# Decoder layer with causal top-32 attention, gated experts and quantised FFN

A Trainium2 kernel in raw Bass, and a series of changes to it. Each change is traced through the code, then its result is given.

The layer runs over 8 units of two sequences, and each unit has four attention tiles of eight heads. Scores go into `ps_s` in blocks of 16 queries, the scalar engine copies them out and takes exponentials, the vector engine marks the top 32 keys and masks the probabilities, and the tensor engine transposes them and multiplies by `v_sb`. The rest of a unit is the output projection, layer norms, an expert mixture and a quantised feed-forward step; `k` and `v` of later units are computed ahead into rings of six slots. Each engine walks its own part of `SCHEDULE`, and explicit semaphores that count units, tiles or rounds order the engines against each other.

## The inputs

The reference program's inputs, by name, type and shape:

~~~text
x: float32 [16, 128, 256]
ctx_512: float32 [16, 128, 128]
itok_BxS2xS_0_7: int32 [16, 128, 128]
L0_attn_Wq: float32 [256, 256]
L0_attn_bq: float32 [256]
L0_attn_Wk: float32 [256, 256]
L0_attn_bk: float32 [256]
L0_attn_Wv: float32 [256, 256]
L0_attn_bv: float32 [256]
L0_attn_Wo: float32 [256, 256]
L0_attn_bo: float32 [256]
L0_xattn_proj_in: float32 [8, 512, 256]
L0_xattn_proj_out: float32 [8, 256, 512]
L0_ffn_weight: float32 [256, 256]
~~~

## The kernel

This version passes the check below. Parts that the changes do not touch are left out, as marked.

~~~python
from contextlib import ExitStack
import concourse.bass as bass
from concourse import mybir
ALU = mybir.AluOpType
ACT = mybir.ActivationFunctionType
AX_X = mybir.AxisListType.X
F32 = mybir.dt.float32
BF16 = mybir.dt.bfloat16
F16 = mybir.dt.float16
I32 = mybir.dt.int32
P = 128
BATCH, SEQ, D = 16, 128, 256
HEADS = 16
DH = D // HEADS
TOPK = 32
EXPERTS, HIDDEN = 8, 512
CD = D // P
CH = HIDDEN // P
UB = 2
UT = UB * SEQ
UNITS = BATCH // UB
HG = P // DH
GROUPS = HEADS // HG
TILES = UB * GROUPS
QB = P // HG
BLOCKS = SEQ // QB
FREE_BLOCKS = TOPK // QB
HALF = BLOCKS // 2
STRIP = 32
STRIPS = [slice(i, i + STRIP) for i in range(0, P, STRIP)]
SH = STRIP // DH
VW = DH + 1
SCALE = DH ** -0.5
EPS = 1e-5
MASKED = -1e30
TAKEN = -3e38
ROUND = 1.5 * 2.0 ** 23
QPOS, QNEG = 7, 8
RING_STEPS = 2 * EXPERTS
STAGED = 2
RING = 6
EXPONENT = 1 << 23
def keys(j):
    return QB * (j + 1)
def pitch(half):
    return QB * (HALF * (half + 1) - 1)
def score_at(j):
    half, i = divmod(j, HALF)
    return (HI_FROM if half else 0) + pitch(half) * i
def prob_at(j):
    return 64 * j if j < HALF else 64 * HALF + P * (j - HALF)
P_COLS = prob_at(BLOCKS)
SEL_FROM = prob_at(FREE_BLOCKS)
HI_FROM = pitch(0) * (HALF - 1) + keys(HALF - 1)
S_COLS = HI_FROM + pitch(1) * (HALF - 1) + keys(BLOCKS - 1)
LO_FROM = 512 - HI_FROM
ROUNDS = TOPK // 8
STAGES = 2 * ROUNDS - 1
SEL_GROUP = (BLOCKS - FREE_BLOCKS) // 2
SEL_STEPS = 2 * STAGES
def expert_steps():
    steps = [("L1", 0, 0), ("L1", 0, 1)]
    for e in range(1, EXPERTS):
        steps += [("L1", e, 0), ("L2", e - 1, 0), ("L1", e, 1), ("L2", e - 1, 1)]
    return steps + [("L2", EXPERTS - 1, 0), ("L2", EXPERTS - 1, 1)]
SLOTS = 4 * EXPERTS
STEADY = {
    "shift0": 1.25, "shift1": 0, "shift2": 1.75, "shift3": -1, "scores": -6.5, "copy_scores": -6.25, "exp": 5.5,
    "select": 2, "pace": 0.75, "keep": 7.25, "turn_probs": 8.5, "copy_probs": 6.75, "turn_probs2": 9.25,
    "copy_probs2": 9.5, "attend": 12.25, "normalise": 13.25, "load_xt": -12.5, "q": -13.5, "copy_q": -12.75,
    "spread_q": -11.5, "k": 24, "copy_k": -14.5, "v": 10, "copy_v": 34.5, "load_x": 16, "load_ctx": 33.25,
    "x_plus_bo": 15.75, "gate_sums": 30, "turn_o": 37, "copy_ot": 36.5, "out_proj": 38.75, "ln1_stats": 39.5,
    "rstd1": 38.75, "ln1_apply": 42, "turn_x1": 41.75, "x1t_high": 42, "x1t_low": 43, "gate_scale": 46.5,
    "experts": 44, "relu": 0, "h_low": 0, "gate_out": 0.5, "gated_add": 0.5, "ln2_stats": 77, "rstd2": 77.5,
    "ln2_apply": 79.75, "turn_x2": 80.5, "x2t_high": 78, "x2t_low": 80.75, "hadamard": 81, "quantise": 82.5,
    "to_q4": 84.25, "turn_q4": 86.75, "copy_q4t": 86.5, "ffn": 88.75, "ffn_scale": 88.5, "ffn_residual": 90,
    "ln3_stats": 98.5, "rstd3": 97.25, "ln3_apply": 100.5, "store": 112.5,
}
FIRST = STEADY | {
    "shift0": 2.5, "shift1": 1.25, "shift2": 0.5, "shift3": -0.25, "scores": -3, "copy_scores": -1.75, "select": 3,
    "copy_probs": 9, "k": -5.75, "x_plus_bo": 24.5, "gate_sums": 31.5, "experts": 42.5, "relu": 0.5, "gate_out": 1.5,
    "h_low": -3.5, "rstd1": 37.75, "copy_v": 5.75, "v": -4.25, "pace": 0.875, "rstd3": 98, "gated_add": 1,
    "turn_o": 36.5, "exp": 6.25, "copy_q4t": 84.5, "copy_k": -5.25, "x2t_high": 78.25, "normalise": 12.5,
    "quantise": 83.5, "load_xt": 3.5, "store": 124, "gate_scale": 48.75, "x1t_low": 42.5, "x2t_low": 82,
    "turn_q4": 86, "ln2_apply": 81.75, "ln2_stats": 76, "load_x": 20.25, "rstd2": 77, "copy_probs2": 9.75,
    "hadamard": 80.75, "copy_ot": 35.25, "spread_q": -14.5, "q": -16.5, "ffn_residual": 89.75, "copy_q": -9.75,
    "load_ctx": 29.25, "ln3_stats": 97, "ffn": 88, "ln1_apply": 41.75,
}
SECOND = STEADY | {
# ... lines 90 to 97 left out
LAST = STEADY | {
# ... lines 99 to 106 left out
PREP_SLOTS = 6.0
PREP = {
# ... lines 109 to 111 left out
AHEAD = {
    "load_xa": 6.25, "k": -0.25, "copy_k": -0.25, "v": 0.75, "copy_v": 1.25, "at1": 10, "at2": 13.75, "at3": 17.5,
    "at4": 24.5, "at5": 43.5, "at6": 55, "at7": 117.75,
}
TILE_STEPS = (("pe", "scores"), ("act", "copy_scores"), ("act", "exp"), ("dve", "keep"), ("pe", "attend"),
              ("dve", "normalise"))
UNIT_STEPS = (
    ("sp", "load_xt"), ("pe", "q"), ("act", "copy_q"), ("pe", "k"), ("act", "copy_k"), ("pe", "v"), ("act", "copy_v"),
    ("sp", "load_ctx"), ("sp", "load_x"), ("pool", "x_plus_bo"), ("pe", "turn_o"), ("act", "copy_ot"),
    ("pe", "out_proj"), ("dve", "ln1_stats"), ("pool", "rstd1"), ("dve", "ln1_apply"), ("pe", "turn_x1"),
    ("act", "x1t_high"), ("dve", "x1t_low"), ("dve", "gate_scale"),
    ("dve", "ln2_stats"), ("pool", "rstd2"), ("dve", "ln2_apply"), ("pe", "turn_x2"), ("act", "x2t_high"),
    ("dve", "x2t_low"), ("pe", "hadamard"), ("dve", "quantise"), ("act", "to_q4"), ("pe", "turn_q4"),
    ("act", "copy_q4t"), ("pe", "ffn"), ("dve", "ffn_scale"), ("pool", "ffn_residual"), ("dve", "ln3_stats"),
    ("pool", "rstd3"), ("dve", "ln3_apply"), ("sp", "store"),
)
AHEAD_STEPS = (("sp", "load_xa"), ("pe", "k"), ("act", "copy_k"), ("pe", "v"), ("act", "copy_v"))
PREP_STEPS = (("sp", "load_w"), ("act", "w_squares"), ("pe", "w_sum"), ("dve", "w_scale"), ("act", "w_high"),
              ("pool", "w1_low"), ("pool", "w2_low"))
def build_schedule():
    placed = []
    def put(slot, engine, name, v, *args):
        placed.append((slot, (engine, name, v, args)))
# ... lines 135 to 174 left out
SCHEDULE = build_schedule()
def decoder_layer(nc, x, xt, ctx_w, itok, wqt, bq, wkt, bk, wvt, bv, wot, bo, w1t, w2t, ffnt,
                  c_ident, c_hadamard, c_causal, c_heads, out):
    with ExitStack() as stack:
        def sb(name, shape, dt=F32):
            return stack.enter_context(nc.sbuf_tensor(name, shape, dt))
        def sem(name):
            return stack.enter_context(nc.semaphore(name))
        def bank(name):
            return stack.enter_context(nc.psum_tensor(name, [P, 512], F32))
# ... lines 185 to 206 left out
        minus_half = sb("minus_half", [P, UB])
        xt_sb, xa_sb = sb("xt_sb", [P, CD, UT]), sb("xa_sb", [P, CD, UT])
        qt_sb = sb("qt_sb", [P, GROUPS, UT])
        kt_sb = sb("kt_sb", [P, RING, GROUPS, UT])
        q_spread = sb("q_spread", [P, TILES, BLOCKS, SH, QB])
        v_sb = sb("v_sb", [P, RING, UB * HEADS, VW])
        s_sb = sb("s_sb", [P, 2, S_COLS])
        top8 = sb("top8", [P, 2, BLOCKS, 8])
        next8 = sb("next8", [P, BLOCKS, 8])
        neg_max = sb("neg_max", [P, 2, BLOCKS])
        taken = sb("taken", [P, P_COLS])
        p_sb = sb("p_sb", [P, 2, P_COLS])
        pt_sb = sb("pt_sb", [P, 2, HG, BLOCKS, QB])
        rsum = sb("rsum", [P, HG])
        o_sb = sb("o_sb", [P, UB, D])
        ot_sb = sb("ot_sb", [P, CD, UT])
        x_sb = sb("x_sb", [P, UB, D])
        xb_sb = sb("xb_sb", [P, UB, D])
        t1 = sb("t1", [P, UB, D])
        t3 = sb("t3", [P, UB, D])
        stats = sb("stats", [P, 3, UB, 6])
        meanvar = sb("meanvar", [P, 3, UB, 2])
        var_eps = sb("var_eps", [P, 3, UB])
        rstd = sb("rstd", [P, 3, UB])
        x1 = sb("x1", [P, UB, D])
        x1t_hi, x1t_lo = sb("x1t_hi", [P, CD, UT], F16), sb("x1t_lo", [P, CD, UT], F16)
        x2 = sb("x2", [P, UB, D])
        x2t_hi, x2t_lo = sb("x2t_hi", [P, CD, UT], F16), sb("x2t_lo", [P, CD, UT], F16)
        out_sb = sb("out_sb", [P, UB, D])
        had_sb, ffn_sb = out_sb, x2
        ctx_sb = sb("ctx_sb", [P, UB, SEQ])
# ... lines 238 to 254 left out
        ps_s = stack.enter_context(nc.psum_tensor("ps_s", [P, 1024], F32))
# ... lines 256 to 260 left out
        s_const, s_qk, s_vo, s_ffnw = sem("s_const"), sem("s_qk"), sem("s_vo"), sem("s_ffnw")
        w_loaded = [sem(f"w_loaded{i}") for i in range(STAGED)]
        w_squared, w_summed, w_step, w_high_ready, w1_low_step, w2_low_step, w2_low_ready, w_undo_step, had_cast = (
            sem(n) for n in ("w_squared", "w_summed", "w_step", "w_high_ready", "w1_low_step", "w2_low_step",
                             "w2_low_ready",
                             "w_undo_step", "had_cast"))
        s_xt, s_xa, s_x, s_ctx, s_store = sem("xt_loaded"), sem("xa_loaded"), sem("x_loaded"), sem("ctx_loaded"), sem("out_stored")
        zeroed, pool_const, cast_done, ffn_prep, ffn_abs, ffn_sum = (
            sem("zeroed"), sem("pool_const"), sem("cast_done"), sem("ffn_prep"), sem("ffn_abs"), sem("ffn_sum"))
        q_ready, k_ready, v_ready, s_ready, pt_ready, pv_ready = (
            sem(n) for n in ("q_ready", "k_ready", "v_ready", "s_ready", "pt_ready", "pv_ready"))
        ot_ready, y_ready, x1t_ready, l1_done, l2_done = (
            sem(n) for n in ("ot_ready", "y_ready", "x1t_ready", "l1_done", "l2_done"))
# ... lines 274 to 287 left out
            sem("dve_held"), sem("pool_held"), sem("act_held"), sem("pe_held"))
        s_zeroed = sem("s_zeroed")
        quant_step, inv_ready, f_scaled = sem("quant_step"), sem("inv_ready"), sem("f_scaled")
        spread_ready, xb_ready, h_low_done = sem("spread_ready"), sem("xb_ready"), sem("h_low_done")
        eps_added = [sem(f"eps_added{i}") for i in range(3)]
        rstd_ready = [sem(f"rstd_ready{i}") for i in range(3)]
        MISC = {
            "q": (q_copied, 1, lambda k: 1), "k": (k_copied, 1, lambda k: 1), "v": (v_copied, 1, lambda k: 1),
            "attend": (o_ready, TILES, lambda k: k + 1), "turn_o": (ot_copied, 1, lambda k: 1),
            "out_proj": (t1_ready, 1, lambda k: 1), "turn_x1": (x1t_low, 1, lambda k: 1),
            "turn_x2": (x2t_low, 1, lambda k: 1),
            "hadamard": (quant_step, 4, lambda k: 3), "turn_q4": (q4t_copied, 1, lambda k: 1),
            "ffn": (f_scaled, 1, lambda k: 1),
        }
        def walk(engine, step, eng):
            for e, name, v, args in SCHEDULE:
                if e == engine:
                    step(name, v, *args)
        def wait(eng, s, value):
            if value > 0:
                eng.wait_ge(s, value)
        block = stack.enter_context(nc.Block())
        @block.sync
        def _(sp):
            def rows(a):
                return a.rearrange("(c p) n -> p c n", p=P)
            def load_xt(v):
                wait(sp, q_ready, v)
                if v == 1:
                    sp.wait_ge(k_ready, 1)
                    sp.wait_ge(v_ready, 1)
                sp.dma_start(xt_sb[:, :, :], rows(xt)[:, :, v * UT:(v + 1) * UT]).then_inc(s_xt, 16)
            def step(name, v, *args):
                if name == "load_xt":
                    if v > 0:
                        load_xt(v)
                elif name == "load_xa":
                    wait(sp, k_ready, v if v > 1 else 0)
                    wait(sp, v_ready, v if v > 1 else 0)
                    sp.dma_start(xa_sb[:, :, :], rows(xt)[:, :, v * UT:(v + 1) * UT]).then_inc(s_xa, 16)
                elif name == "load_x":
                    wait(sp, xb_ready, v)
                    sp.dma_start(x_sb[:, :, :], x.rearrange("b s d -> s b d")[:, v * UB:(v + 1) * UB, :])\
                        .then_inc(s_x, 16)
                elif name == "load_ctx":
                    wait(sp, gate_summed, UB * v)
                    sp.dma_start(ctx_sb[:, :, :], ctx_w.rearrange("b s k -> s b k")[:, v * UB:(v + 1) * UB, :])\
                        .then_inc(s_ctx, 16)
                    sp.dma_start(itok_sb[:, :, :], itok.rearrange("b s k -> s b k")[:, v * UB:(v + 1) * UB, :])\
                        .then_inc(s_ctx, 16)
                elif name == "load_w":
                    e, = args
                    wait(sp, w1_low_ready, e - STAGED + 1)
                    wait(sp, w2_low_ready, e - STAGED + 1)
                    sp.dma_start(w1_raw[:, e % STAGED, :, :], rows(w1t[e])).then_inc(w_loaded[e % STAGED], 16)
                    sp.dma_start(w2_raw[:, e % STAGED, :, :], rows(w2t[e])).then_inc(w_loaded[e % STAGED], 16)
                elif name == "store":
                    sp.wait_ge(out_ready, v + 1)
                    sp.dma_start(out.rearrange("b s d -> s b d")[:, v * UB:(v + 1) * UB, :], out_sb[:, :, :])\
                        .then_inc(s_store, 16)
# ... lines 348 to 361 left out
        CONSTS = 5 * 16
        @block.gpsimd
        def _(pool):
# ... lines 365 to 369 left out
            def step(name, v, *args):
                if name == "spread_q":
                    k, = args
                    b, g = divmod(k, GROUPS)
                    pool.wait_ge(q_copied, v + 1)
                    wait(pool, s_ready, TILES * (v - 1) + k + 1)
                    q_in = qt_sb[:, g, b * SEQ:(b + 1) * SEQ].rearrange("p (j a q) -> p j a q", a=1, q=QB)
                    nc.gpsimd.tensor_tensor(
                        q_spread[:, k, :, :, :], q_in.broadcast_to([P, BLOCKS, SH, QB]),
                        head_mask[:, :].rearrange("p (a h c) -> p a h c", a=1, c=1).broadcast_to([P, BLOCKS, SH, QB]),
                        ALU.mult).then_inc(spread_ready, 1)
                elif name == "x_plus_bo":
                    pool.wait_ge(s_x, 16 * (v + 1))
                    if v == 0:
                        pool.wait_ge(s_vo, 64)
                    wait(pool, t1_ready, v)
                    for b in range(UB):
                        last = nc.gpsimd.tensor_tensor(xb_sb[:, b, :], x_sb[:, b, :], bo_sb[:, :], ALU.add)
                    last.then_inc(xb_ready, 1)
                elif name == "h_low":
                    e, z = args
                    i = RING_STEPS * v + 2 * e + z
                    pool.wait_ge(relu_done, 2 * i + 2)
                    wait(pool, l2_done, RING_STEPS * v + 2 * e - 2)
                    nc.gpsimd.tensor_tensor(h_lo[:, e % 2, 2 * z:2 * z + 2, :], h_raw[:, z, :, :],
                                            h_hi[:, e % 2, 2 * z:2 * z + 2, :], ALU.subtract)\
                        .then_inc(h_low_done, 1)
                elif name in ("w1_low", "w2_low"):
                    e, = args
                    i, raw, hi, lo, step_done, ready = (
                        (0, w1_raw, w1_hi, w1_lo, w1_low_step, w1_low_ready) if name == "w1_low" else
                        (1, w2_raw, w2_hi, w2_lo, w2_low_step, w2_low_ready))
                    pool.wait_ge(w_high_ready, 2 * e + i + 1)
                    nc.gpsimd.tensor_scalar(raw[:, e % STAGED, :, :], raw[:, e % STAGED, :, :],
                                            w_pow[:, e, i:i + 1], 1.0, ALU.mult, ALU.mult).then_inc(step_done, 1)
                    pool.wait_ge(step_done, e + 1)
                    nc.gpsimd.tensor_tensor(lo[:, e, :, :], raw[:, e % STAGED, :, :], hi[:, e, :, :],
                                            ALU.subtract).then_inc(ready, 1)
                elif name == "gated_add":
                    e, = args
                    pool.wait_ge(go_done, EXPERTS * v + e + 1)
                    prev = x1 if e == 0 else acc
                    wait(pool, acc_done, EXPERTS * v + e)
                    if e == 0:
                        wait(pool, x2_ready, v)
                    nc.gpsimd.tensor_tensor(acc[:, :, :], go_sb[:, e % 2, :, :], prev[:, :, :], ALU.add)\
                        .then_inc(acc_done, 1)
                elif name == "ffn_residual":
                    pool.wait_ge(f_scaled, v + 1)
                    wait(pool, out_ready, v)
                    nc.gpsimd.tensor_tensor(t3[:, :, :], f_sb[:, :, :], x2[:, :, :], ALU.add).then_inc(t3_ready, 1)
                elif name in ("rstd1", "rstd2", "rstd3"):
                    i = int(name[-1]) - 1
                    pool.wait_ge(stat_step[i], 2 * (v + 1))
                    pool.sem_inc(pool_held, 1)
                    nc.gpsimd.tensor_scalar(var_eps[:, i, :], meanvar[:, i, :, 1], EPS, None, ALU.add)\
                        .then_inc(eps_added[i], 1)
                    pool.wait_ge(eps_added[i], v + 1)
                    nc.gpsimd.tensor_tensor(rstd[:, i, :], var_eps[:, i, :], minus_half[:, :], ALU.pow)\
                        .then_inc(rstd_ready[i], 1)
            walk("pool", step, pool)
        @block.scalar
        def _(act):
            act.wait_ge(s_const, CONSTS)
            act.activation(ident_h[:, :], ident[:, :], ACT.Copy)
            act.activation(causal_h[:, :], causal[:, :], ACT.Copy).then_inc(cast_done, 1)
            def step(name, v, *args):
                n = TILES * v + args[0] if name in ("exp", "copy_scores", "copy_probs") else None
                if name == "copy_q":
                    act.wait_ge(q_ready, v + 1)
                    wait(act, spread_ready, TILES * v)
                    for g in range(GROUPS):
                        last = act.activation(qt_sb[:, g, :], ps_misc[:, g * UT:(g + 1) * UT], ACT.Identity,
                                              bias=bq_sb[:, g:g + 1])
                    last.then_inc(q_copied, 1)
                elif name == "copy_k":
                    act.wait_ge(k_ready, v + 1)
                    wait(act, s_ready, TILES * (v - RING + 1))
                    for g in range(GROUPS):
                        last = act.activation(kt_sb[:, v % RING, g, :], ps_misc[:, g * UT:(g + 1) * UT], ACT.Identity,
                                              bias=bk_sb[:, g:g + 1])
                    last.then_inc(k_copied, 1)
                elif name == "copy_v":
                    act.wait_ge(v_ready, v + 1)
                    wait(act, pv_ready, TILES * (v - RING + 1))
                    act.activation(v_sb[:, v % RING, :, 0:DH], ps_misc[:, :].rearrange("p (h d) -> p h d", d=DH),
                                   ACT.Copy).then_inc(v_copied, 1)
                elif name == "copy_scores":
                    k, = args
                    wait(act, p_ready, n - 1)
                    act.wait_ge(s_ready, n + 1)
                    act.activation(s_sb[:, k % 2, :], ps_s[:, LO_FROM:LO_FROM + S_COLS], ACT.Copy).then_inc(s_copied, 1)
                elif name == "exp":
                    k, = args
                    act.wait_ge(max_ready, n + 1)
                    act.sem_inc(act_held, 1)
                    act.activation(neg_max[:, k % 2, :], top8[:, k % 2, :, 0], ACT.Copy, scale=-SCALE)\
                        .then_inc(nmax_ready, 1)
                    act.wait_ge(nmax_ready, n + 1)
                    wait(act, pt_ready, 2 * n - 2)
                    if n < TILES * UNITS - 1:
                        act.wait_ge(s_copied, n + 2)
                    for j in range(BLOCKS):
                        m, at = QB * (j + 1), prob_at(j)
                        dst = p_sb[:, k % 2, at:at + m] if j < FREE_BLOCKS else ps_e[:, at - SEL_FROM:at - SEL_FROM + m]
                        last = act.activation(dst, s_sb[:, k % 2, score_at(j):score_at(j) + m], ACT.Exp,
                                              bias=neg_max[:, k % 2, j:j + 1], scale=SCALE)
                    last.then_inc(e_ready, 1)
                elif name == "copy_probs":
                    k, half = args
                    rows = P if half else P // 2
                    act.wait_ge(pt_ready, 2 * n + half + 1)
                    wait(act, pv_ready, n - 1)
                    act.activation(
                        pt_sb[0:rows, k % 2, :, HALF * half:HALF * (half + 1), :].rearrange("p h j q -> p j h q"),
                        ps_pt[0:rows, :].rearrange("p (j h q) -> p j h q", h=HG, q=QB), ACT.Copy)\
                        .then_inc(pt_copied, 1)
                elif name == "copy_ot":
                    act.wait_ge(ot_ready, v + 1)
                    if v == 0:
                        act.wait_ge(s_vo, 64)
                    for c in range(CD):
                        last = act.activation(ot_sb[:, c, :], ps_misc[:, c * UT:(c + 1) * UT], ACT.Identity,
                                              bias=bv_sb[:, c:c + 1])
                    last.then_inc(ot_copied, 1)
                elif name in ("x1t_high", "x2t_high"):
                    ready, dst, done = ((x1t_ready, x1t_hi, x1t_high) if name == "x1t_high"
                                        else (x2t_ready, x2t_hi, x2t_high))
                    act.wait_ge(ready, v + 1)
                    act.activation(dst[:, :, :], ps_misc[:, :].rearrange("p (c t) -> p c t", c=CD), ACT.Copy)\
                        .then_inc(done, 1)
# ... lines 501 to 522 left out
                elif name == "ffn_abs":
                    act.wait_ge(s_ffnw, 32)
                    act.activation(tmp_a[:, :, :], ffn_sb[:, :, :], ACT.Abs).then_inc(ffn_abs, 1)
                    act.activation(had_h[:, :, :], had_sb[:, :, :], ACT.Copy).then_inc(had_cast, 1)
                elif name == "w_squares":
                    e, = args
# ... lines 529 to 549 left out
        def _(pe):
            misc_before = [None]
            def take_misc(name, v, k=0):
                if misc_before[0] is not None:
                    s, per_unit, count, v0, k0 = misc_before[0]
                    pe.wait_ge(s, v0 * per_unit + count(k0))
                misc_before[0] = (*MISC[name], v, k)
            def project(w, x_in, ready):
                for g in range(GROUPS):
                    for c in range(CD):
                        last = pe.matmul(ps_misc[:, g * UT:(g + 1) * UT], w[:, c, g * P:(g + 1) * P],
                                         x_in[:, c, :], start=c == 0, stop=c == CD - 1)
                last.then_inc(ready, 1)
            def wait_for_x(v):
                if v == 0:
                    pe.wait_ge(s_xt, 16)
                else:
                    pe.wait_ge(s_xa, 16 * v)
                return xt_sb if v == 0 else xa_sb
            def rows_by(lhs_parts, rhs, ready):
                terms = [(lhs, c) for c in range(CD) for lhs in lhs_parts]
                for b in range(UB):
                    for n, (lhs, c) in enumerate(terms):
                        last = pe.matmul(ps_misc[:, b * D:(b + 1) * D], lhs[:, c, b * SEQ:(b + 1) * SEQ],
                                         rhs[:, c, :], start=n == 0, stop=n == len(terms) - 1)
                last.then_inc(ready, 1)
            def turn(src, idn, ready, dst):
                for c in range(CD):
                    for b in range(UB):
                        last = pe.transpose(dst[:, c * UT + b * SEQ:c * UT + (b + 1) * SEQ],
                                            src[:, b, c * P:(c + 1) * P], idn[:, :])
                last.then_inc(ready, 1)
            def step(name, v, *args):
                if name in MISC:
                    take_misc(name, v, *args)
                if name == "q":
                    pe.wait_ge(s_xt, 16 * (v + 1))
                    project(wq_sb, xt_sb, q_ready)
                elif name == "k":
# ... lines 589 to 599 left out
                elif name == "scores":
# ... lines 601 to 606 left out
                    pe.wait_ge(k_copied, v + 1)
                    wait(pe, p_ready, n - 1)
                    wait(pe, s_copied, n)
                    wait(pe, s_zeroed, 1)
                    pe.sem_inc(pe_held, 1)
# ... lines 612 to 616 left out
                                pe.matmul(ps_s[STRIPS[s ^ half], to:to + keys(j)],
                                          q_spread[at, k, j, :, :].rearrange("p h q -> p (h q)"),
                                          kt_sb[at, v % RING, g, b * SEQ:b * SEQ + keys(j)], start=i == 0, stop=True,
                                          skip_group_check=True)
                    for half in range(2):
                        to, step_by = LO_FROM + score_at(HALF * half) + keys(HALF * half), pitch(half) + QB
                        for s, at in enumerate(STRIPS):
                            own = ps_s[STRIPS[s ^ half], to - step_by:to + (HALF - 1) * step_by]\
                                .rearrange("p (i c) -> p i c", i=HALF)
                            last = pe.matmul(own[:, :, step_by - QB:step_by], ident_h[at, at],
                                             causal_h[at, :].rearrange("p (i c) -> p i c", i=HALF),
                                             start=False, stop=True, skip_group_check=True)
                    last.then_inc(s_ready, 1)
                elif name == "turn_probs":
                    k, half = args
                    n = TILES * v + k
                    pe.wait_ge(p_ready, n + 1)
                    wait(pe, pt_copied, 2 * n + half)
                    for i in range(HALF):
                        at = prob_at(HALF * half + i)
                        last = pe.transpose(ps_pt[:, i * P:(i + 1) * P], p_sb[:, k % 2, at:at + P], ident[:, :])
                    last.then_inc(pt_ready, 1)
                elif name == "attend":
                    k, = args
                    n = TILES * v + k
                    b, g = divmod(k, GROUPS)
                    pe.wait_ge(pt_copied, 2 * n + 2)
                    pe.wait_ge(v_copied, v + 1)
                    for h in range(HG):
                        for s, rows in enumerate(STRIPS):
                            last = pe.matmul(ps_misc[rows, h * VW:(h + 1) * VW],
                                             pt_sb[:, k % 2, h ^ SH * (s // 2), 2 * s:2 * s + 2, :]
                                             .rearrange("p j q -> p (j q)"),
                                             v_sb[:, v % RING, b * HEADS + g * HG + h, :], start=True, stop=True)
                    last.then_inc(pv_ready, 1)
                elif name == "turn_o":
                    pe.wait_ge(o_ready, TILES * (v + 1))
                    turn(o_sb, ident, ot_ready, ps_misc)
                elif name == "out_proj":
                    pe.wait_ge(ot_copied, v + 1)
# ... lines 657 to 717 left out
        def _(dve):
            V = nc.vector
            def layernorm_stats(i, src, v):
                for b in range(UB):
                    last = V.bn_stats(stats[:, i, b, :], src[:, b, :])
                last.then_inc(stat_step[i], 1)
                dve.wait_ge(stat_step[i], 2 * v + 1)
                dve.sem_inc(dve_held, 1)
                for b in range(UB):
                    last = V.bn_aggr(meanvar[:, i, b, :], stats[:, i, b, :])
                last.then_inc(stat_step[i], 1)
            def layernorm_apply(i, dst, src, v, ready):
                dve.wait_ge(rstd_ready[i], v + 1)
                dve.sem_inc(dve_held, 1)
                for b in range(UB):
                    last = V.tensor_scalar(dst[:, b, :], src[:, b, :], meanvar[:, i, b, 0:1], rstd[:, i, b:b + 1],
                                           ALU.subtract, ALU.mult)
                last.then_inc(ready, 1)
            def step(name, v, *args):
                if name == "first_max":
                    k, = args
                    n = TILES * v + k
                    dve.wait_ge(s_copied, n + 1)
                    wait(dve, e_ready, n - 1)
                    dve.sem_inc(dve_held, 1)
# ... lines 743 to 746 left out
                elif name == "select":
                    k, r = args
                    n = TILES * v + k
                    if r == 0:
                        dve.wait_ge(max_ready, n + 1)
                        wait(dve, p_ready, n)
                    for i, j in enumerate(range(FREE_BLOCKS, BLOCKS)):
                        m = QB * (j + 1)
                        t = taken[:, prob_at(j):prob_at(j) + m]
                        if r > 0 and i % SEL_GROUP == 0:
                            dve.wait_ge(sel_step, SEL_STEPS * n + 2 * (r - 1) + i // SEL_GROUP + 1)
                        if i % SEL_GROUP == 0:
                            dve.sem_inc(dve_held, 1)
                        if r % 2 == 1:
                            last = V.max(next8[:, j, :], t)
                        elif r == 0:
                            last = V.match_replace(t, top8[:, k % 2, j, :],
                                                   s_sb[:, k % 2, score_at(j):score_at(j) + m], TAKEN)
                        else:
                            last = V.match_replace(t, next8[:, j, :], t, TAKEN)
                        if i % SEL_GROUP == SEL_GROUP - 1:
                            last.then_inc(sel_step, 1)
                elif name == "keep":
                    k, = args
                    n = TILES * v + k
                    dve.wait_ge(e_ready, n + 1)
                    dve.wait_ge(sel_step, SEL_STEPS * (n + 1))
                    wait(dve, pt_ready, 2 * n - 2)
                    V.scalar_tensor_tensor(p_sb[:, k % 2, SEL_FROM:P_COLS], taken[:, SEL_FROM:P_COLS], TAKEN, ps_e,
                                           ALU.is_equal, ALU.mult).then_inc(p_ready, 1)
                elif name == "normalise":
                    k, = args
                    n = TILES * v + k
                    b, g = divmod(k, GROUPS)
                    dve.wait_ge(pv_ready, n + 1)
                    wait(dve, ot_ready, v)
                    pv = ps_misc[:, 0:HG * VW].rearrange("p (h c) -> p h c", c=VW)
                    V.reciprocal(rsum[:, :], pv[:, :, DH]).then_inc(rsum_ready, 1)
                    dve.wait_ge(rsum_ready, n + 1)
                    V.tensor_tensor(o_sb[:, b, g * P:(g + 1) * P].rearrange("p (h c) -> p h c", c=DH),
                                    pv[:, :, 0:DH],
                                    rsum[:, :].rearrange("p (h a) -> p h a", a=1).broadcast_to([P, HG, DH]),
                                    ALU.mult).then_inc(o_ready, 1)
                elif name == "ln1_stats":
                    dve.wait_ge(y_ready, v + 1)
# ... lines 792 to 801 left out
                elif name == "gate_sums":
                    b, = args
                    dve.wait_ge(s_ctx, 32 * (v + 1))
                    for e in range(EXPERTS):
                        last = V.scalar_tensor_tensor(gate_part[:, b, e, :], itok_sb[:, b, :], float(e),
# ... lines 807 to 809 left out
                elif name == "gate_scale":
# ... lines 811 to 813 left out
                    undo = w_undo[:, :].rearrange("p (b e) -> p b e", b=1).broadcast_to([P, UB, EXPERTS])
                    V.tensor_tensor(gate[:, :, :], gate_raw[:, :, :], undo, ALU.mult).then_inc(gate_ready, 1)
                elif name in ("x1t_low", "x2t_low"):
                    high, hi, lo, done = ((x1t_high, x1t_hi, x1t_lo, x1t_low) if name == "x1t_low"
# ... lines 818 to 835 left out
                elif name == "w_scale":
# ... lines 837 to 846 left out
                    if e == EXPERTS - 1:
                        dve.wait_ge(w_step, 3 * EXPERTS)
                        V.tensor_scalar(w_inv[:, :, :].bitcast(I32), w_pow[:, :, :].bitcast(I32), -1.0,
                                        254.0 * EXPONENT, ALU.mult, ALU.add).then_inc(w_undo_step, 1)
                        dve.wait_ge(w_undo_step, 1)
                        V.tensor_tensor(w_undo[:, :], w_inv[:, :, 0], w_inv[:, :, 1], ALU.mult)\
# ... lines 853 to 885 left out
                        last = V.scalar_tensor_tensor(f_sb[:, b, :], ps_misc[:, b * D:(b + 1) * D],
                                                      xscale[:, b:b + 1], wscale[:, :], ALU.mult, ALU.mult)
                    last.then_inc(f_scaled, 1)
                elif name == "ln3_stats":
                    dve.wait_ge(t3_ready, v + 1)
                    layernorm_stats(2, t3, v)
                elif name == "ln3_apply":
                    dve.wait_ge(s_store, 16 * (v + 1))
                    layernorm_apply(2, out_sb, t3, v, out_ready)
            V.memset(ps_s[:, :], 0.0).then_inc(s_zeroed, 1)
            for b in (taken, p_sb):
                last = V.memset(b[:], 0.0)
            last.then_inc(zeroed, 1)
            dve.wait_ge(zeroed, 1)
            walk("dve", step, dve)
_INPUTS = ["x", "xt", "ctx_w", "itok", "wqt", "bq", "wkt", "bk", "wvt", "bv", "wot", "bo", "w1t", "w2t", "ffnt",
           "c_ident", "c_hadamard", "c_causal", "c_heads"]
def kernel(x, ctx_512, itok_BxS2xS_0_7, L0_attn_Wq, L0_attn_bq, L0_attn_Wk, L0_attn_bk, L0_attn_Wv, L0_attn_bv,
# ... lines 904 to 909 left out
    while had.shape[0] < D:
        had = np.block([[had, had], [had, -had]])
    def by_chunk(bias):
        return np.asarray(bias).reshape(CD, P).T
    row, col = np.arange(P)[:, None], np.arange(P)[None, :]
    arrays = {
# ... lines 916 to 925 left out
        "c_causal": np.tile(np.where(col[:, :QB] > row % QB, MASKED, 0.0), (1, HALF)).astype(np.float32),
# ... lines 927 to 930 left out
    args = [nc.dram_tensor(n, a.shape, mb.dt.from_np(a.dtype), kind="ExternalInput").ap() for n, a in arrays.items()]
    out = nc.dram_tensor("out", (BATCH, SEQ, D), mb.dt.float32, kind="ExternalOutput").ap()
# ... lines 933 to 936 left out
~~~

## The check

Each version is built for the chip and then run in the instruction-level simulator with its race detector on. The run must end, and the outputs must be finite and agree with the reference within bounds. A version can fail by a data race (a PSUM bank conflict among them), a semaphore race, a deadlock, NaN or inf, wrong values, a read of memory that it has not written, or a refusal by the build. The simulator fills memory that was never written with NaN and refuses most reads of bytes that still belong to an earlier tile.

## Change 1, to the kernel above

~~~diff
--- before.py
+++ after.py
@@ -123,7 +123,7 @@
     ("dve", "ln2_stats"), ("pool", "rstd2"), ("dve", "ln2_apply"), ("pe", "turn_x2"), ("act", "x2t_high"),
     ("dve", "x2t_low"), ("pe", "hadamard"), ("dve", "quantise"), ("act", "to_q4"), ("pe", "turn_q4"),
     ("act", "copy_q4t"), ("pe", "ffn"), ("dve", "ffn_scale"), ("pool", "ffn_residual"), ("dve", "ln3_stats"),
-    ("pool", "rstd3"), ("dve", "ln3_apply"), ("sp", "store"),
+    ("pool", "rstd3"), ("act", "ln3_apply"), ("sp", "store"),
 )
 AHEAD_STEPS = (("sp", "load_xa"), ("pe", "k"), ("act", "copy_k"), ("pe", "v"), ("act", "copy_v"))
 PREP_STEPS = (("sp", "load_w"), ("act", "w_squares"), ("pe", "w_sum"), ("dve", "w_scale"), ("act", "w_high"),
@@ -228,6 +228,7 @@
         meanvar = sb("meanvar", [P, 3, UB, 2])
         var_eps = sb("var_eps", [P, 3, UB])
         rstd = sb("rstd", [P, 3, UB])
+        minus_mean = sb("minus_mean", [P, 3, UB])
         x1 = sb("x1", [P, UB, D])
         x1t_hi, x1t_lo = sb("x1t_hi", [P, CD, UT], F16), sb("x1t_lo", [P, CD, UT], F16)
         x2 = sb("x2", [P, UB, D])
@@ -291,6 +292,7 @@
         spread_ready, xb_ready, h_low_done = sem("spread_ready"), sem("xb_ready"), sem("h_low_done")
         eps_added = [sem(f"eps_added{i}") for i in range(3)]
         rstd_ready = [sem(f"rstd_ready{i}") for i in range(3)]
+        centred = [sem(f"centred{i}") for i in range(3)]
         MISC = {
             "q": (q_copied, 1, lambda k: 1), "k": (k_copied, 1, lambda k: 1), "v": (v_copied, 1, lambda k: 1),
             "attend": (o_ready, TILES, lambda k: k + 1), "turn_o": (ot_copied, 1, lambda k: 1),
@@ -424,7 +426,10 @@
                     pool.sem_inc(pool_held, 1)
                     nc.gpsimd.tensor_scalar(var_eps[:, i, :], meanvar[:, i, :, 1], EPS, None, ALU.add)\
                         .then_inc(eps_added[i], 1)
-                    pool.wait_ge(eps_added[i], v + 1)
+                    if i == 0:
+                        nc.gpsimd.tensor_scalar(minus_mean[:, i, :], meanvar[:, i, :, 0], -1.0, None, ALU.mult)\
+                            .then_inc(eps_added[i], 1)
+                    pool.wait_ge(eps_added[i], (2 if i == 0 else 1) * (v + 1))
                     nc.gpsimd.tensor_tensor(rstd[:, i, :], var_eps[:, i, :], minus_half[:, :], ALU.pow)\
                         .then_inc(rstd_ready[i], 1)
             walk("pool", step, pool)
@@ -433,6 +438,15 @@
             act.wait_ge(s_const, CONSTS)
             act.activation(ident_h[:, :], ident[:, :], ACT.Copy)
             act.activation(causal_h[:, :], causal[:, :], ACT.Copy).then_inc(cast_done, 1)
+            def layernorm_apply(i, dst, src, v, ready):
+                act.wait_ge(rstd_ready[i], v + 1)
+                for b in range(UB):
+                    last = act.activation(dst[:, b, :], src[:, b, :], ACT.Identity, bias=minus_mean[:, i, b:b + 1])
+                last.then_inc(centred[i], 1)
+                act.wait_ge(centred[i], v + 1)
+                for b in range(UB):
+                    last = act.activation(dst[:, b, :], dst[:, b, :], ACT.Copy, scale=rstd[:, i, b:b + 1])
+                last.then_inc(ready, 1)
             def step(name, v, *args):
                 n = TILES * v + args[0] if name in ("exp", "copy_scores", "copy_probs") else None
                 if name == "copy_q":
@@ -484,6 +498,9 @@
                         pt_sb[0:rows, k % 2, :, HALF * half:HALF * (half + 1), :].rearrange("p h j q -> p j h q"),
                         ps_pt[0:rows, :].rearrange("p (j h q) -> p j h q", h=HG, q=QB), ACT.Copy)\
                         .then_inc(pt_copied, 1)
+                elif name == "ln3_apply":
+                    act.wait_ge(s_store, 16 * (v + 1))
+                    layernorm_apply(2, out_sb, t3, v, out_ready)
                 elif name == "copy_ot":
                     act.wait_ge(ot_ready, v + 1)
                     if v == 0:
@@ -889,9 +906,6 @@
                 elif name == "ln3_stats":
                     dve.wait_ge(t3_ready, v + 1)
                     layernorm_stats(2, t3, v)
-                elif name == "ln3_apply":
-                    dve.wait_ge(s_store, 16 * (v + 1))
-                    layernorm_apply(2, out_sb, t3, v, out_ready)
             V.memset(ps_s[:, :], 0.0).then_inc(s_zeroed, 1)
             for b in (taken, p_sb):
                 last = V.memset(b[:], 0.0)
~~~

The change moves `ln3_apply` from the vector engine to the scalar engine as a subtract pass and a scale pass, with a negated mean computed on GPSIMD under `if i == 0`. Two things are to be checked: whether the `minus_mean` column that `layernorm_apply(2, ...)` reads is written before that read, and whether each wait on `eps_added[i]` matches the increments made for that `i`.

`layernorm_apply(2, out_sb, t3, v, out_ready)` is the scalar engine's call, and its first pass takes `bias=minus_mean[:, i, b:b + 1]` with `i` equal to 2. The buffer is `[P, 3, UB]`, and its name is new, so only lines of the diff can write it. The one writer is the GPSIMD `tensor_scalar` under `if i == 0`. `i = int(name[-1]) - 1` makes that the `rstd1` step, which fills `minus_mean[:, 0, :]`. In `rstd3` the index is 2 and the branch is skipped.

The counts on `eps_added[i]` agree. Index 0 gets two increments per unit against a wait of `2 * (v + 1)`, and indices 1 and 2 get one against `v + 1`. Nothing stalls there: the `ALU.pow` of `rstd3` runs and `rstd_ready[2]` reaches 1 in unit 0.

That semaphore says nothing of `minus_mean[:, 2, :]`. Once past it, the first activation of unit 0, at `b` = 0, reads `minus_mean[:, 2, 0:1]`, which no instruction has written. A chip would add whatever bytes lie there in place of the negated mean.

Verdict: it reads memory that it has not written, or goes out of bounds.

Result: the version read memory that it had not written, or went out of bounds.

~~~text
RuntimeError: Attempt to read data for sbuf tensor minus_mean (id: 60) accessed memory that's uninitialized
~~~

## Change 2, to the kernel above

~~~diff
--- before.py
+++ after.py
@@ -620,12 +620,10 @@
                                           skip_group_check=True)
                     for half in range(2):
                         to, step_by = LO_FROM + score_at(HALF * half) + keys(HALF * half), pitch(half) + QB
-                        for s, at in enumerate(STRIPS):
-                            own = ps_s[STRIPS[s ^ half], to - step_by:to + (HALF - 1) * step_by]\
-                                .rearrange("p (i c) -> p i c", i=HALF)
-                            last = pe.matmul(own[:, :, step_by - QB:step_by], ident_h[at, at],
-                                             causal_h[at, :].rearrange("p (i c) -> p i c", i=HALF),
-                                             start=False, stop=True, skip_group_check=True)
+                        own = ps_s[:, to - step_by:to + (HALF - 1) * step_by].rearrange("p (i c) -> p i c", i=HALF)
+                        last = pe.matmul(own[:, :, step_by - QB:step_by], ident_h[:, :],
+                                         causal_h[:, :].rearrange("p (i c) -> p i c", i=HALF),
+                                         start=False, stop=True, skip_group_check=True)
                     last.then_inc(s_ready, 1)
                 elif name == "turn_probs":
                     k, half = args
@@ -643,9 +641,10 @@
                     pe.wait_ge(pt_copied, 2 * n + 2)
                     pe.wait_ge(v_copied, v + 1)
                     for h in range(HG):
-                        for s, rows in enumerate(STRIPS):
+                        for half in range(2):
+                            rows = slice(HALF * QB * half, HALF * QB * (half + 1))
                             last = pe.matmul(ps_misc[rows, h * VW:(h + 1) * VW],
-                                             pt_sb[:, k % 2, h ^ SH * (s // 2), 2 * s:2 * s + 2, :]
+                                             pt_sb[:, k % 2, h ^ SH * half, HALF * half:HALF * (half + 1), :]
                                              .rearrange("p j q -> p (j q)"),
                                              v_sb[:, v % RING, b * HEADS + g * HG + h, :], start=True, stop=True)
                     last.then_inc(pv_ready, 1)
~~~

The change merges the four strip-wise causal-mask matmuls of each half into one full-height matmul, and the four attend matmuls of each head into two 64-row ones. Two things are to be checked: whether the full-height matmul adds to `ps_s` the same mask as the strips placed by `s ^ half`, and whether each 64-column slice of `pt_sb` holds the head and blocks its `ps_misc` rows need.

A row of `c_causal` is `np.where(col[:, :QB] > row % QB, MASKED, 0.0)`, so it depends on the row modulo 16, and the four 32-row strips of `causal_h` are equal. Strip `s` at `STRIPS[s ^ half]` and row p at row p give one mask. Zeros of `ident_h[at, at]` already met `MASKED` entries, so the wider identity adds only further zero products. The columns stay: four groups of 16 between 304 and 512 for half 0, and between 576 and 976 for half 1, each half inside one 512-column bank. The score matmuls wrote these columns in every quadrant, and the Trainium skill ("PSUM — Partial Sum Buffer") states that a matmul without `first_mm` adds where the bit is set. `s_ready` still gains 1 per tile.

In `attend`, `s // 2` equals `half`, so both strips of a half used head index `h ^ SH * half`. Strips 0 and 1 covered blocks 0 to 3, strips 2 and 3 blocks 4 to 7. Block j, query q lands on row 16j + q either way, from the same `pt_sb` elements.

Verdict: it passes the check.

Result: the version passed the check.

## Change 3, to the kernel above

~~~diff
--- before.py
+++ after.py
@@ -58,6 +58,10 @@
 STAGES = 2 * ROUNDS - 1
 SEL_GROUP = (BLOCKS - FREE_BLOCKS) // 2
 SEL_STEPS = 2 * STAGES
+DROP = FREE_BLOCKS
+DROPPED = keys(DROP) - TOPK
+DROP_STAGES = 2 * (DROPPED // 8)
+KEEP_FROM = prob_at(DROP + 1)
 def expert_steps():
     steps = [("L1", 0, 0), ("L1", 0, 1)]
     for e in range(1, EXPERTS):
@@ -211,6 +215,8 @@
         q_spread = sb("q_spread", [P, TILES, BLOCKS, SH, QB])
         v_sb = sb("v_sb", [P, RING, UB * HEADS, VW])
         s_sb = sb("s_sb", [P, 2, S_COLS])
+        s_rev = sb("s_rev", [P, 2, keys(DROP)])
+        dropped = sb("dropped", [P, keys(DROP)])
         top8 = sb("top8", [P, 2, BLOCKS, 8])
         next8 = sb("next8", [P, BLOCKS, 8])
         neg_max = sb("neg_max", [P, 2, BLOCKS])
@@ -458,7 +464,10 @@
                     k, = args
                     wait(act, p_ready, n - 1)
                     act.wait_ge(s_ready, n + 1)
-                    act.activation(s_sb[:, k % 2, :], ps_s[:, LO_FROM:LO_FROM + S_COLS], ACT.Copy).then_inc(s_copied, 1)
+                    act.activation(s_sb[:, k % 2, :], ps_s[:, LO_FROM:LO_FROM + S_COLS], ACT.Copy)
+                    at = LO_FROM + score_at(DROP)
+                    act.activation(s_rev[:, k % 2, ::-1], ps_s[:, at:at + keys(DROP)], ACT.Copy, scale=-1.0)\
+                        .then_inc(s_copied, 1)
                 elif name == "exp":
                     k, = args
                     act.wait_ge(max_ready, n + 1)
@@ -757,7 +766,13 @@
                             dve.wait_ge(sel_step, SEL_STEPS * n + 2 * (r - 1) + i // SEL_GROUP + 1)
                         if i % SEL_GROUP == 0:
                             dve.sem_inc(dve_held, 1)
-                        if r % 2 == 1:
+                        if j == DROP:
+                            s = dropped[:, :] if r > 1 else s_rev[:, k % 2, :]
+                            if r < DROP_STAGES and r % 2 == 0:
+                                last = V.max(next8[:, j, :], s)
+                            elif r < DROP_STAGES:
+                                last = V.match_replace(dropped[:, :], next8[:, j, :], s, TAKEN)
+                        elif r % 2 == 1:
                             last = V.max(next8[:, j, :], t)
                         elif r == 0:
                             last = V.match_replace(t, top8[:, k % 2, j, :],
@@ -772,8 +787,10 @@
                     dve.wait_ge(e_ready, n + 1)
                     dve.wait_ge(sel_step, SEL_STEPS * (n + 1))
                     wait(dve, pt_ready, 2 * n - 2)
-                    V.scalar_tensor_tensor(p_sb[:, k % 2, SEL_FROM:P_COLS], taken[:, SEL_FROM:P_COLS], TAKEN, ps_e,
-                                           ALU.is_equal, ALU.mult).then_inc(p_ready, 1)
+                    V.scalar_tensor_tensor(p_sb[:, k % 2, SEL_FROM:SEL_FROM + keys(DROP)], dropped[:, ::-1], TAKEN,
+                                           ps_e[:, 0:keys(DROP)], ALU.not_equal, ALU.mult)
+                    V.scalar_tensor_tensor(p_sb[:, k % 2, KEEP_FROM:P_COLS], taken[:, KEEP_FROM:P_COLS], TAKEN,
+                                           ps_e[:, KEEP_FROM - SEL_FROM:], ALU.is_equal, ALU.mult).then_inc(p_ready, 1)
                 elif name == "normalise":
                     k, = args
                     n = TILES * v + k
~~~

The change selects block `DROP` by marking its lowest `DROPPED` scores in a negated, reversed copy, and splits `keep` in two. Two things are to be checked: whether the `s_rev` rounds mark exactly the `DROPPED` lowest entries in `dropped`, equal masked scores included, and whether the `p_sb` columns between `SEL_FROM + keys(DROP)` and `KEEP_FROM` are zero when `turn_probs` reads them.

`keys(DROP)` is 48, so `DROPPED` is 16 and `DROP_STAGES` is 4. Rounds 0 and 2 put the eight largest negated scores into `next8`; rounds 1 and 3 write `TAKEN` into `dropped`, one mark per value, the count that `ROUNDS = TOPK // 8` rests on. Two pairs mark 16 entries and leave 32. Query q of the block has 15 − q masked keys, all near −1e30. Negated they are the largest and number at most 15, so all are marked, with the q + 1 lowest real scores. Each round waits on `sel_step` of the one before. Block 4 ends the first group even where `DROP` issues nothing, so 14 increments per tile remain.

Columns 176 to 191 of `p_sb` are zeroed by `V.memset(b[:], 0.0)` before the walk. `exp` writes `p_sb` only at 0 to 15 and 64 to 95, and the two parts of `keep` write 128 to 175 and 192 to 767. No printed instruction writes the gap after that, so `turn_probs` reads zeros. `dropped` is rewritten only behind `wait(dve, p_ready, n)`, after the previous tile's `keep`.

Verdict: it passes the check.

Result: the version passed the check.

## Change 4, to the kernel above

~~~diff
--- before.py
+++ after.py
@@ -643,9 +643,10 @@
                     pe.wait_ge(pt_copied, 2 * n + 2)
                     pe.wait_ge(v_copied, v + 1)
                     for h in range(HG):
-                        for s, rows in enumerate(STRIPS):
+                        for half in range(2):
+                            rows = slice(HALF * QB * half, HALF * QB * (half + 1))
                             last = pe.matmul(ps_misc[rows, h * VW:(h + 1) * VW],
-                                             pt_sb[:, k % 2, h ^ SH * (s // 2), 2 * s:2 * s + 2, :]
+                                             pt_sb[:, k % 2, h ^ SH * half, HALF * half:HALF * (half + 1), :]
                                              .rearrange("p j q -> p (j q)"),
                                              v_sb[:, v % RING, b * HEADS + g * HG + h, :], start=True, stop=True)
                     last.then_inc(pv_ready, 1)
~~~

The change replaces the four 32-row attend matmuls of each head with two 64-row matmuls, one per half of the query blocks. Two things are to be checked: whether both strips of a half need the same head index `h ^ SH * half` of `pt_sb`, and whether the `HALF` blocks flattened by `p j q -> p (j q)` reach the same rows of `ps_misc` as before.

`s // 2` is 0 for strips 0 and 1 and 1 for strips 2 and 3, so `h ^ SH * (s // 2)` took one value per half: h for blocks 0 to 3, h ^ 2 for blocks 4 to 7. The scores lie that way. `ps_s[STRIPS[s ^ half], to:to + keys(j)]` swaps neighbouring strips in half 1, and a strip holds `SH` = 2 heads, so head h stands at place h ^ 2 there. `h ^ SH * half` names the same place for both strips.

Flattened, block j and query q form column 16(j − 4·half) + q of a 64-column operand, and the output starts at row 64·half, which gives row 16j + q. A strip gave 32s + 16(j − 2s) + q, the same row. All 128 partitions of the same `pt_sb` elements are read, so no new bytes enter.

Each output is one complete product with `start=True, stop=True`, so clearing the bits of two quadrants loses no partial sum. `pv_ready` still gains 1 per tile, on the last matmul issued.

Verdict: it passes the check.

Result: the version passed the check.

## Change 5, to the kernel above

~~~diff
--- before.py
+++ after.py
@@ -55,6 +55,8 @@
 S_COLS = HI_FROM + pitch(1) * (HALF - 1) + keys(BLOCKS - 1)
 LO_FROM = 512 - HI_FROM
 ROUNDS = TOPK // 8
+PT_FROM, PT_COLS = (0, 2), (2, HALF)
+TURNED = (0, 2, 1, 3)
 STAGES = 2 * ROUNDS - 1
 SEL_GROUP = (BLOCKS - FREE_BLOCKS) // 2
 SEL_STEPS = 2 * STAGES
@@ -65,6 +67,8 @@
     return steps + [("L2", EXPERTS - 1, 0), ("L2", EXPERTS - 1, 1)]
 SLOTS = 4 * EXPERTS
 STEADY = {
+    "move_v": -4,
+    "move_v": 2,
     "shift0": 1.25, "shift1": 0, "shift2": 1.75, "shift3": -1, "scores": -6.5, "copy_scores": -6.25, "exp": 5.5,
     "select": 2, "pace": 0.75, "keep": 7.25, "turn_probs": 8.5, "copy_probs": 6.75, "turn_probs2": 9.25,
     "copy_probs2": 9.5, "attend": 12.25, "normalise": 13.25, "load_xt": -12.5, "q": -13.5, "copy_q": -12.75,
@@ -77,6 +81,8 @@
     "ln3_stats": 98.5, "rstd3": 97.25, "ln3_apply": 100.5, "store": 112.5,
 }
 FIRST = STEADY | {
+    "move_v": 6,
+    "move_v": 8,
     "shift0": 2.5, "shift1": 1.25, "shift2": 0.5, "shift3": -0.25, "scores": -3, "copy_scores": -1.75, "select": 3,
     "copy_probs": 9, "k": -5.75, "x_plus_bo": 24.5, "gate_sums": 31.5, "experts": 42.5, "relu": 0.5, "gate_out": 1.5,
     "h_low": -3.5, "rstd1": 37.75, "copy_v": 5.75, "v": -4.25, "pace": 0.875, "rstd3": 98, "gated_add": 1,
@@ -117,7 +123,7 @@
               ("dve", "normalise"))
 UNIT_STEPS = (
     ("sp", "load_xt"), ("pe", "q"), ("act", "copy_q"), ("pe", "k"), ("act", "copy_k"), ("pe", "v"), ("act", "copy_v"),
-    ("sp", "load_ctx"), ("sp", "load_x"), ("pool", "x_plus_bo"), ("pe", "turn_o"), ("act", "copy_ot"),
+    ("sp", "load_ctx"), ("sp", "load_x"), ("act", "move_v"), ("pool", "x_plus_bo"), ("pe", "turn_o"), ("act", "copy_ot"),
     ("pe", "out_proj"), ("dve", "ln1_stats"), ("pool", "rstd1"), ("dve", "ln1_apply"), ("pe", "turn_x1"),
     ("act", "x1t_high"), ("dve", "x1t_low"), ("dve", "gate_scale"),
     ("dve", "ln2_stats"), ("pool", "rstd2"), ("dve", "ln2_apply"), ("pe", "turn_x2"), ("act", "x2t_high"),
@@ -210,13 +216,14 @@
         kt_sb = sb("kt_sb", [P, RING, GROUPS, UT])
         q_spread = sb("q_spread", [P, TILES, BLOCKS, SH, QB])
         v_sb = sb("v_sb", [P, RING, UB * HEADS, VW])
+        v_low = sb("v_low", [P, 2, UB * HEADS, VW])
         s_sb = sb("s_sb", [P, 2, S_COLS])
         top8 = sb("top8", [P, 2, BLOCKS, 8])
         next8 = sb("next8", [P, BLOCKS, 8])
         neg_max = sb("neg_max", [P, 2, BLOCKS])
         taken = sb("taken", [P, P_COLS])
         p_sb = sb("p_sb", [P, 2, P_COLS])
-        pt_sb = sb("pt_sb", [P, 2, HG, BLOCKS, QB])
+        pt_sb = sb("pt_sb", [P, 2, HG, sum(PT_COLS), QB])
         rsum = sb("rsum", [P, HG])
         o_sb = sb("o_sb", [P, UB, D])
         ot_sb = sb("ot_sb", [P, CD, UT])
@@ -264,7 +271,7 @@
             sem(n) for n in ("w_squared", "w_summed", "w_step", "w_high_ready", "w1_low_step", "w2_low_step",
                              "w2_low_ready",
                              "w_undo_step", "had_cast"))
-        s_xt, s_xa, s_x, s_ctx, s_store = sem("xt_loaded"), sem("xa_loaded"), sem("x_loaded"), sem("ctx_loaded"), sem("out_stored")
+        s_xt, s_xa, s_x, s_ctx, s_store, s_low = sem("xt_loaded"), sem("xa_loaded"), sem("x_loaded"), sem("ctx_loaded"), sem("out_stored"), sem("v_moved")
         zeroed, pool_const, cast_done, ffn_prep, ffn_abs, ffn_sum = (
             sem("zeroed"), sem("pool_const"), sem("cast_done"), sem("ffn_prep"), sem("ffn_abs"), sem("ffn_sum"))
         q_ready, k_ready, v_ready, s_ready, pt_ready, pv_ready = (
@@ -477,13 +484,17 @@
                     last.then_inc(e_ready, 1)
                 elif name == "copy_probs":
                     k, half = args
-                    rows = P if half else P // 2
+                    at, cols = PT_FROM[half], PT_COLS[half]
                     act.wait_ge(pt_ready, 2 * n + half + 1)
                     wait(act, pv_ready, n - 1)
                     act.activation(
-                        pt_sb[0:rows, k % 2, :, HALF * half:HALF * (half + 1), :].rearrange("p h j q -> p j h q"),
-                        ps_pt[0:rows, :].rearrange("p (j h q) -> p j h q", h=HG, q=QB), ACT.Copy)\
+                        pt_sb[:, k % 2, :, at:at + cols, :].rearrange("p h j q -> p j h q"),
+                        ps_pt[:, 0:cols * P].rearrange("p (j h q) -> p j h q", h=HG, q=QB), ACT.Copy)\
                         .then_inc(pt_copied, 1)
+                elif name == "move_v":
+                    act.wait_ge(v_copied, v + 1)
+                    wait(act, pv_ready, TILES * (v - 1))
+                    act.dma_start(v_low[64:P, v % 2, :, :], v_sb[0:64, v % RING, :, :]).then_inc(s_low, 16)
                 elif name == "copy_ot":
                     act.wait_ge(ot_ready, v + 1)
                     if v == 0:
@@ -632,8 +643,8 @@
                     n = TILES * v + k
                     pe.wait_ge(p_ready, n + 1)
                     wait(pe, pt_copied, 2 * n + half)
-                    for i in range(HALF):
-                        at = prob_at(HALF * half + i)
+                    for i in range(PT_COLS[half]):
+                        at = i * P if half == 0 else prob_at(HALF + TURNED[i])
                         last = pe.transpose(ps_pt[:, i * P:(i + 1) * P], p_sb[:, k % 2, at:at + P], ident[:, :])
                     last.then_inc(pt_ready, 1)
                 elif name == "attend":
@@ -642,12 +653,17 @@
                     b, g = divmod(k, GROUPS)
                     pe.wait_ge(pt_copied, 2 * n + 2)
                     pe.wait_ge(v_copied, v + 1)
+                    pe.wait_ge(s_low, 16 * (v + 1))
                     for h in range(HG):
                         for s, rows in enumerate(STRIPS):
+                            of = b * HEADS + g * HG + h
+                            on, at, values = ((slice(0, 64), 0, v_sb[0:64, v % RING, of, :]),
+                                              (slice(64, P), 0, v_low[64:P, v % 2, of, :]),
+                                              (slice(0, P), 2, v_sb[:, v % RING, of, :]),
+                                              (slice(0, P), 4, v_sb[:, v % RING, of, :]))[s]
                             last = pe.matmul(ps_misc[rows, h * VW:(h + 1) * VW],
-                                             pt_sb[:, k % 2, h ^ SH * (s // 2), 2 * s:2 * s + 2, :]
-                                             .rearrange("p j q -> p (j q)"),
-                                             v_sb[:, v % RING, b * HEADS + g * HG + h, :], start=True, stop=True)
+                                             pt_sb[on, k % 2, h ^ SH * (s // 2), at:at + 2, :]
+                                             .rearrange("p j q -> p (j q)"), values, start=True, stop=True)
                     last.then_inc(pv_ready, 1)
                 elif name == "turn_o":
                     pe.wait_ge(o_ready, TILES * (v + 1))
~~~

The change packs the first-half probabilities two blocks per transpose into a smaller `pt_sb`, and copies the low rows of `v_sb` into `v_low` by DMA for `attend`. Two things are to be checked: whether the `pt_sb` columns each strip reads hold the query blocks its `ps_misc` rows stand for, and whether `s_low` and `pv_ready` order every `v_low` transfer against its readers.

In half 0 `turn_probs` transposes `p_sb` columns 0 to 127 and 128 to 255. Column 0 of `pt_sb` then holds block 0 on partitions 0 to 63 and block 1 on 64 to 127; column 1 holds blocks 2 and 3. In half 1 `TURNED` puts blocks 4, 6, 5, 7 into columns 2 to 5. Strip 0 reads partitions 0 to 63 of columns 0 and 1, which are blocks 0 and 2; strip 1 reads blocks 1 and 3, strip 2 blocks 4 and 6, strip 3 blocks 5 and 7.

`v_low` alternates over two slots. `move_v` waits for `pv_ready` at 4(v − 1), which covers every attend of unit v − 2, and `attend` waits for `s_low` at `16 * (v + 1)`. Neither wait affects which query a row stands for.

`ps_misc` rows 16 to 31 thus carry block 2 and rows 32 to 47 block 1; blocks 5 and 6 trade places likewise. `normalise` scales row for row into `o_sb`, and `turn_o` and `copy_ot` keep that order, while `x_sb` is loaded by token. Token 24 receives the attention output of query 40, and 40 that of 24: finite, wrong values.

Verdict: it gives wrong values.

Result: the version gave wrong values.

~~~text
output 0 (16, 128, 256): relative error 2.274e-01 (under 2e-2 is asked for); farthest at (0, 35, 61): -0.8607209324836731 for 0.9621046185493469
~~~
